# A change to a kernel

A Trainium2 kernel in raw Bass. Each change is traced through the code before it is run; then its result is given, and at the end why.

## The inputs

The reference program's inputs, by name, type and shape:

~~~text
dense_ctx: float32 [512, 16]
ids: int32 [512, 50]
tbl_0: float32 [1250, 300]
tbl_1: float32 [12500, 300]
tbl_2: float32 [1250, 300]
tbl_3: float32 [1250, 300]
tbl_4: float32 [1000, 300]
tbl_5: float32 [1000, 300]
tbl_6: float32 [1250, 300]
tbl_7: float32 [12500, 300]
tbl_8: float32 [12500, 300]
tbl_9: float32 [1250, 300]
tbl_10: float32 [1000, 300]
tbl_11: float32 [1250, 300]
tbl_12: float32 [12500, 300]
tbl_13: float32 [1000, 300]
tbl_14: float32 [1250, 300]
tbl_15: float32 [1250, 300]
tbl_16: float32 [1250, 300]
tbl_17: float32 [1250, 300]
tbl_18: float32 [1250, 300]
tbl_19: float32 [12500, 300]
tbl_20: float32 [1000, 300]
tbl_21: float32 [1000, 300]
tbl_22: float32 [1250, 300]
tbl_23: float32 [1250, 300]
tbl_24: float32 [1000, 300]
tbl_25: float32 [1000, 300]
tbl_26: float32 [1250, 300]
tbl_27: float32 [12500, 300]
tbl_28: float32 [1250, 300]
tbl_29: float32 [1000, 300]
tbl_30: float32 [1000, 300]
tbl_31: float32 [1000, 300]
tbl_32: float32 [1000, 300]
tbl_33: float32 [1000, 300]
tbl_34: float32 [1250, 300]
tbl_35: float32 [1000, 300]
tbl_36: float32 [1000, 300]
tbl_37: float32 [1250, 300]
tbl_38: float32 [1000, 300]
tbl_39: float32 [1250, 300]
tbl_40: float32 [1000, 300]
tbl_41: float32 [1000, 300]
tbl_42: float32 [1000, 300]
tbl_43: float32 [1250, 300]
tbl_44: float32 [1250, 300]
tbl_45: float32 [1250, 300]
tbl_46: float32 [1000, 300]
tbl_47: float32 [1000, 300]
tbl_48: float32 [1000, 300]
tbl_49: float32 [1000, 300]
r_label_embedding: float32 [512, 200, 300]
W_top1: float32 [216, 512]
b_top1: float32 [512]
W_top2: float32 [512, 256]
b_top2: float32 [256]
W_top3: float32 [256, 1]
L0_rec_w1: float32 [300, 8]
L0_rec_b1: float32 [8]
L0_rec_w2: float32 [8, 1]
L0_rec_w3: float32 [300, 8]
L0_rec_b3: float32 [8]
L0_rec_w4: float32 [8, 1]
L0_rec_w5: float32 [600, 300]
L0_rec_b5: float32 [300]
L0_rec_w6: float32 [300, 300]
L0_rec_b6: float32 [300]
L0_rec_w7: float32 [44850, 300]
L0_rec_b7: float32 [300]
L0_rec_w8: float32 [600, 300]
L0_rec_b8: float32 [300]
L0_rec_v: float32 [300, 4]
~~~

## The kernel

This version passes the check below. Lines that stand in the diff are not repeated here, as marked.

~~~python
from contextlib import ExitStack
import numpy as np
import concourse.bass as bass
from concourse import mybir
F32 = mybir.dt.float32
F32R = mybir.dt.float32r
I32 = mybir.dt.int32
ALU = mybir.AluOpType
ACT = mybir.ActivationFunctionType
AX = mybir.AxisListType
P = 128
B, F, E, K = 512, 50, 300, 200
T = 8
C = 4
BT = B // P
EC, ECH = 3, E // 3
CTX, H1, H2 = 16, 512, 256
KZ = K // 2
PAD = float(np.float32(-2 ** 32 + 1))
PAIRS = E * (E - 1) // 2
DG, TP = 5, 125
MIX = 2 * TP
MR = (E - MIX) // 2
TR = 2 + 2 * DG
ROUNDS = E // 2 // DG
TLAST = TR - 1
HD = E + E // 2
REP = HD - MIX
assert MR * DG == TP and ROUNDS * DG * 2 == E
TH = TR // 2
GF = 10
FG = F // GF
GR = 8
DR = 5
JR = 2
# ... lines 36 to 42 stand in the diff
    if k < 2:
        return k, None
    return (2, k - 2) if k < 2 + DG else (3, (k - 1 - DG) % DG)
def pair_order():
    p = np.arange(TP)
    row = np.stack([MIX + MR * k + p // DG if k < 2 else TP * (block(k)[0] - 2) + p for k in range(TR)])
    shift = np.stack([p % DG if k < 2 else 0 * p + block(k)[1] for k in range(TR)])
    step = DG * (1 + np.arange(ROUNDS))[:, None, None]
    i, j, n = (row + shift) + 0 * step, row + step, row + 0 * step
    there = (step - shift < E // 2) | (n < TP) | (n >= E - (E // 2 - TP))
    return i % E, j % E, there
def build(nc, a, out):
    with ExitStack() as ctx:
        def sb(name, shape, dt=F32):
            return ctx.enter_context(nc.sbuf_tensor(name, shape, dt))
        def pb(name, shape):
            return ctx.enter_context(nc.psum_tensor(name, shape, F32))
        def sem(name):
            return ctx.enter_context(nc.semaphore(name))
        stream = sb("stream", [P, GR, GF * E])
        vi, vj = (stream[:, FG, n * ROUNDS * TR * C:(n + 1) * ROUNDS * TR * C]
                  .rearrange("p (n c) -> p n c", c=C) for n in range(2))
        raw = sb("raw", [P, 2, TH * E])
# ... lines 66 to 74 stand in the diff
        flat = first[:, :, :].rearrange("p t n -> p (t n)")
        taken = [0]
        def part(n):
            taken[0] += n
            assert taken[0] <= TR * B
            return slice(taken[0] - n, taken[0])
        diag = flat[:, part(DR * 2 * P)].rearrange("p (r a n) -> p r a n", r=DR, a=2)
# ... lines 82 to 109 stand in the diff
        es = sb("es", [P, 2, F])
        pr = sb("pr", [P, 2, 2, F])
        absum = sb("absum", [P, F])
        padded = sb("padded", [P, F], I32)
        padrow = sb("padrow", [P, F])
        nmax = sb("nmax", [P, 2])
        psum_ = sb("psum_", [P, 2])
# ... lines 117 to 124 stand in the diff
        s_wa = sem("w5_w6_w8_loaded")
        s_top = sem("top_weights_loaded")
        s_gat = [sem(f"gathered_{n}") for n in range(GR)]
        s_raw = [sem(f"w7_loaded_{s}") for s in range(2)]
        s_wh = sem("w7_high_ready")
        s_wl = sem("w7_low_ready")
        s_lab = [sem(f"labels_loaded_{s}") for s in range(LR)]
        s_ident = sem("ident_ready")
        s_wsp = sem("score_weights_summed")
        s_wsc = sem("score_weights_ready")
        s_g = sem("g_ready")
        s_gp = sem("g_product_ready")
        s_jf = sem("junk_free")
        s_ajf = sem("act_junk_free")
        s_df = sem("diag_free")
        s_sc = sem("scores_ready")
        s_e1 = sem("score_exp_ready")
        s_ab = sem("abs_ready")
        s_ms = sem("mask_steps")
        s_mx = sem("max_ready")
        s_p = sem("softmax_exp_ready")
        s_rd = sem("rden_ready")
        s_d = [sem("diag1_ready"), sem("diag2_ready")]
        s_pool = sem("pools_summed")
        s_te = sem("tail_evacuated")
        s_tp = sem("tail_products")
        s_hw = sem("h_written")
        s_fi = [sem(f"first_factors_loaded_{n}") for n in range(4)]
        s_se = [sem(f"second_factors_loaded_{n}") for n in range(4)]
        s_cr = sem("cross_ready")
        s_crh = sem("cross_high_ready")
        s_cl = sem("cross_low_ready")
        s_cf = sem("cross_free")
        s_ch = sem("chain_products")
        s_che = sem("chain_evacuated")
        s_o8 = sem("o8_summed")
        s_o8t = sem("o8_taken")
        s_lu = sem("labels_used")
        s_z = sem("z_ready")
        s_zt = sem("z_taken")
        s_ml = sem("tower_products")
        s_mle = sem("tower_evacuated")
        s_out = sem("out_written")
# ... lines 168 to 180 stand in the diff
        def _(sp):
            sp.dma_start(ids[:, :, :], a["ids"].rearrange("(t p) f -> p t f", p=P)).then_inc(s_ids, 16)
            sp.dma_start(w12, a["w24"]).then_inc(s_pre, 16)
            sp.dma_start(wsw, a["w13"]).then_inc(s_pre, 16)
            sp.dma_start(vi, a["vi"]).then_inc(s_v, 16)
            sp.dma_start(vj, a["vj"]).then_inc(s_v, 16)
            sp.dma_start(w5, a["w5"].rearrange("(c p) e -> p c e", p=ECH)).then_inc(s_wa, 16)
            sp.dma_start(w6, a["w6"].rearrange("(c p) e -> p c e", p=ECH)).then_inc(s_wa, 16)
            sp.dma_start(w8[:, :, :], a["w8"].rearrange("(c p) e -> p c e", p=ECH)).then_inc(s_wa, 16)
            for n, name in enumerate(("b5", "b6", "b7", "b8")):
                sp.dma_start(brow[0:1, n, :], a[name].rearrange("(o e) -> o e", o=1)).then_inc(s_wa, 16)
            sp.dma_start(raw[:, 0, :], a["w7"][0, 0]).then_inc(s_raw[0], 16)
            def copies(ap):
# ... lines 194 to 200 stand in the diff
                at = E - MIX
                sp.dma_start(h_copies[0:at, :, bs], copies(hT[ECH - at:ECH, 2, :])).then_inc(s_hw, 16)
                sp.dma_start(h_copies[at:at + ECH, :, bs], copies(hT[:, 0, :])).then_inc(s_hw, 16)
                sp.dma_start(h_copies[at + ECH:REP, :, bs], copies(hT[0:REP - at - ECH, 1, :])).then_inc(s_hw, 16)
            def second_factors(r, n):
                if n < 2:
                    src = h_copies[bass.ds(DG * r + DG + MR * n, MR), :, :].rearrange("r a b -> (r a) b")
# ... lines 208 to 231 stand in the diff
                sp.dma_start(raw[:, s, :], src).then_inc(s_raw[s], 16)
            def round_loads(r, more):
                sp.wait_ge(s_cr, TR * (r - 1) + 2)
                second_factors(r, 0)
                second_factors(r, 1)
                w7_half(r, 1)
                sp.wait_ge(s_cr, TR * (r - 1) + 2 + DG)
                second_factors(r, 2)
                if more:
                    w7_half(r + 1, 0)
# ... lines 242 to 253 stand in the diff
            sp.dma_start(ctxT, a["ctxT"]).then_inc(s_top, 16)
            sp.dma_start(wt2, a["wt2"].rearrange("(c p) n -> p c n", p=P)).then_inc(s_top, 16)
# ... lines 256 to 267 stand in the diff
        def _(pool):
            pool.memset(ident[:, :], 0.0).then_inc(s_ident, 1)
            pool.memset(ones[:, :], 1.0).then_inc(s_ident, 1)
            pool.wait_ge(s_ident, 2)
            pool.affine_select(out=ident[:, :], in_=ident[:, :], compare_op=ALU.not_equal, fill=1.0, base=0,
                               pattern=[[-1, P]], channel_multiplier=1).then_inc(s_ident, 1)
            pool.wait_ge(s_ids, 16)
            for t in range(BT):
                for f in range(F):
                    slot, _ = group(t, f // GF)
                    if f % GF == 0:
                        n = FG * t + f // GF
                        if n == FG:
                            pool.wait_ge(s_g, 1)
                        if n >= GR:
                            pool.wait_ge(s_df, GF * (n - GR + 1) + DR)
                    at = f % GF * E
                    pool.indirect_dma_start(stream[:, slot, at:at + E], None, a[f"tbl_{f}"],
                                            bass.IndirectOffsetOnAxis(ids[:, t, f:f + 1], 0)).then_inc(s_gat[slot], 16)
            with pool.Fori(0, ROUNDS) as r:
                for s in range(2):
                    pool.wait_ge(s_wh, 2 * r + s + 1)
                    pool.tensor_tensor(w7l[:, s, :], raw[:, s, :], w7h[:, s, :].bitcast(F32), ALU.subtract)\
                        .then_inc(s_wl, 1)
        @engines.vector
        def _(dve):
            dve.memset(padrow[:, :], PAD).then_inc(s_jf, JR)
            dve.wait_ge(s_v, 32)
            dve.tensor_tensor(vi, vi, vj, ALU.mult).then_inc(s_gp, 1)
            dve.wait_ge(s_gp, 1)
            dve.tensor_reduce(g[:, :], vi, AX.X, ALU.add).then_inc(s_g, 1)
            dve.wait_ge(s_wsp, 1)
            for n in range(2):
                dve.tensor_copy(wsc[:, n, :], acc[:, n, 0:E + 1]).then_inc(s_wsc, 1)
            dve.wait_ge(s_wsc, 2)
            def score(t, grp, i, j):
                slot, _ = group(t, grp)
                f = DR * i + j
                for s in range(2):
                    dve.wait_ge(s_jf, scored(t) + 2 * (GF * grp + f) + s + 1)
# ... lines 308 to 314 stand in the diff
                dve.wait_ge(s_e1, 2 * (t + 1))
                for s in range(2):
                    dve.copy_predicated(es[:, s, :], padded[:, :], padrow[:, :]).then_inc(s_ms, 1)
                dve.wait_ge(s_ms, 4 * t + 3)
# ... lines 319 to 353 stand in the diff
                dve.scalar_tensor_tensor(xp[0:TP, k % XB, :], first[0:TP, k, :], g[0:TP, bass.ds(n, 1)],
                                         second[0:TP, place, :], ALU.mult, ALU.mult).then_inc(s_cr, 1)
            def low(r, k):
                n = TR * r + k
                dve.wait_ge(s_crh, n + 1)
                dve.tensor_tensor(crossl[0:TP, k % CR, :], xp[0:TP, k % XB, :], crossh[0:TP, k % CR, :].bitcast(F32),
                                  ALU.subtract).then_inc(s_cl, 1)
            dve.wait_ge(s_te, STEPS * BT)
            for k in range(TR):
                cross(0, k)
                if k >= AHEAD:
                    low(0, k - AHEAD)
            with dve.Fori(1, ROUNDS - 1) as r:
                for k in range(TR):
                    cross(r, k)
                    low(r if k >= AHEAD else r - 1, (k - AHEAD) % TR)
            for k in range(TLAST):
                cross(ROUNDS - 1, k)
                low(ROUNDS - 1 if k >= AHEAD else ROUNDS - 2, (k - AHEAD) % TR)
            for k in range(TLAST - AHEAD, TLAST):
                low(ROUNDS - 1, k)
            with dve.Fori(0, BT // 2) as h:
                for c in range(2 * LC):
                    if c % LC == 0:
# ... lines 378 to 391 stand in the diff
        def _(act):
            act.wait_ge(s_wsc, 2)
            def absum_of(t, grp, i, j):
                slot, _ = group(t, grp)
                f = DR * i + j
# ... lines 397 to 408 stand in the diff
                                   accum_out=psum_[:, s:s + 1]).then_inc(s_p, 1)
                act.wait_ge(s_p, 2 * (t + 1))
            def chunks(ap):
                return ap.rearrange("p (c b) -> p c b", b=P)
            def tail(t, n):
                if n:
                    act.wait_ge(s_tp, (STEPS - 1) * t + n)
                if n == 0:
                    act.wait_ge(s_pool, t + 1)
                    act.wait_ge(s_rd, t + 1)
                    for s in range(2):
# ... lines 420 to 465 stand in the diff
                act.wait_ge(s_raw[s], 16 * (r + 1))
                if not (isinstance(r, int) and r == 0):
                    act.wait_ge(s_cf, TR * r + TH * (s - 1) + CR)
                act.activation(w7h[:, s, :], raw[:, s, :], ACT.Copy).then_inc(s_wh, 1)
            def cross_high(r, k):
                n = TR * r + k
                act.wait_ge(s_cr, n + 1)
                act.wait_ge(s_cf, n + 1)
                act.activation(crossh[0:TP, k % CR, :], xp[0:TP, k % XB, :], ACT.Copy).then_inc(s_crh, 1)
            def round_(r, tiles, more):
                for k in range(tiles):
                    cross_high(r, k)
                    if k == 2:
                        high(r, 1)
                    if k == 8 and more:
                        high(r + 1, 0)
            high(0, 0)
            round_(0, TR, True)
# ... lines 484 to 514 stand in the diff
            for n in range(2):
                ins = pe.matmul(acc[:, n, 0:E + 1], w12[:, n, :], wsw[:, n, :], start=True, stop=True)
            ins.then_inc(s_wsp, 1)
            pe.wait_ge(s_ident, 3)
            pe.wait_ge(s_wa, 16 * 7)
            pe.wait_ge(s_wsc, 2)
            pe.nop().then_inc(s_df, DR)
            pe.nop().then_inc(s_cf, CR)
            pe.nop().then_inc(s_ajf, 1)
            pe.nop().then_inc(s_zt, 1)
            def weighted(t, grp, i, j, start, stop):
                slot, _ = group(t, grp)
                f = DR * i + j
                for s in range(2):
                    pe.wait_ge(s_d[s], F * t + GF * grp + f + 1)
                    ins = pe.matmul(acc[:, 2 * (t % 2) + s, 0:E], diag[:, j, s, :], stream[:, slot, bass.ds(f * E, E)],
                                    start=start, stop=stop, skip_group_check=True)
                ins.then_inc(s_df, 1)
            def tail(t, n):
                pe.wait_ge(s_te, STEPS * t + n)
                if n == 1:
                    for s in range(2):
# ... lines 537 to 553 stand in the diff
                    slot, count = group(t, grp)
                    pe.wait_ge(s_gat[slot], count)
                    if grp in (0, FG - 1):
                        for f in range(GF):
                            weighted(t, grp, f // DR, f % DR, grp == 0 and f == 0, grp > 0 and f == GF - 1)
                    else:
# ... lines 560 to 574 stand in the diff
                if k % TH == 0:
                    pe.wait_ge(s_wl, 2 * r + k // TH + 1)
                pe.wait_ge(s_cl, TR * r + k + 1)
                s, cols = k // TH, slice(k % TH * E, (k % TH + 1) * E)
                for t in range(BT):
                    bs = slice(t * P, (t + 1) * P)
                    for left, right in ((crossh, w7h), (crossh, w7l), (crossl, w7h)):
                        ins = pe.matmul(acc[:, t, 0:E], left[0:TP, k % CR, bs], right[0:TP, s, cols],
                                        start=False, stop=last and left is crossl, skip_group_check=True)
                ins.then_inc(s_cf, 1)
            with pe.Fori(0, ROUNDS - 1) as r:
                for k in range(TR):
# ... lines 587 to 634 stand in the diff
    lo, hi = np.minimum(i, j), np.maximum(i, j)
    grid = np.full((ROUNDS, TR, P), PAIRS)
    grid[:, :, 0:TP] = np.where(there, lo * (2 * E - 1 - lo) // 2 + hi - lo - 1, PAIRS)
    w7 = np.concatenate([f["L0_rec_w7"], np.zeros((1, E), np.float32)])
    d = {f"tbl_{n}": f[f"tbl_{n}"] for n in range(F)}
    halves = grid.reshape(ROUNDS, 2, TH, P).transpose(0, 1, 3, 2)
    d["w7"] = w7[halves].reshape(ROUNDS, 2, P, TH * E)
    v = np.concatenate([f["L0_rec_v"], np.zeros((1, C), np.float32)])
    for name, n in (("vi", i), ("vj", j)):
        at = np.full((ROUNDS, TR, P), E)
        at[:, :, 0:TP] = np.where(there, n, E)
        d[name] = np.ascontiguousarray(v[at.reshape(ROUNDS * TR, P).T])
    d["ids"] = f["ids"]
    d["w13"] = np.stack([np.concatenate([f[f"L0_rec_w{n}"].T, f[f"L0_rec_b{n}"][:, None]], 1) for n in (1, 3)], 1)
    d["w24"] = np.stack([np.repeat(f[f"L0_rec_w{n}"], P, 1) for n in (2, 4)], 1)
    for n in (5, 6, 8):
        d[f"w{n}"] = f[f"L0_rec_w{n}"]
    for n in (5, 6, 7, 8):
        d[f"b{n}"] = f[f"L0_rec_b{n}"]
    d["lab"] = f["r_label_embedding"].reshape(BT, P, LC, LK * E).transpose(0, 2, 1, 3).reshape(BT * LC, P, LK * E)
    d["wt1"], d["wt2"] = f["W_top1"], f["W_top2"]
    d["wt3"] = np.ascontiguousarray(f["W_top3"].reshape(2, P).T)
    d["bt1"] = np.ascontiguousarray(f["b_top1"].reshape(4, P).T)
    d["bt2"] = np.ascontiguousarray(f["b_top2"].reshape(2, P).T)
    d["ctxT"] = np.ascontiguousarray(f["dense_ctx"].T)
    return {k: np.ascontiguousarray(x) for k, x in d.items()}
def kernel(**inputs):
    import concourse.bacc as bacc
    from concourse.bass_utils import run_bass_kernel_spmd
    nc = bacc.Bacc("TRN2", target_bir_lowering=False, num_devices=1)
    arrays = layout({k: np.asarray(v) for k, v in inputs.items()})
    aps = {k: nc.dram_tensor(f"in_{k}", v.shape, mybir.dt.from_np(v.dtype), kind="ExternalInput").ap()
           for k, v in arrays.items()}
    out = nc.dram_tensor("out_y", (B, 1), F32, kind="ExternalOutput").ap()
    build(nc, aps, out)
    r = run_bass_kernel_spmd(nc, [{f"in_{k}": v for k, v in arrays.items()}], core_ids=[0])
    return r.results[0]["out_y"]
~~~

## The check

Each version is built for the chip and then run in the instruction-level simulator with its race detector on. The run must end, and the outputs must be finite and agree with the reference within bounds. A version can fail by a data race, a semaphore race, a deadlock, NaN or inf, wrong values, a read of memory that it has not written, or a refusal by the build. The simulator fills memory that was never written with NaN and refuses most reads of bytes that still belong to an earlier tile.

## Change 1, to the kernel above

~~~diff
--- before.py
+++ after.py
@@ -36,7 +36,7 @@
 XB = 4
 CR = 4
 LK = 10
-LR = 8
+LR = 10
 LC = K // LK
 assert TR % XB == 0 and TR % CR == 0 and (2 * LC) % LR == 0 and LK == GF and GF == 2 * DR and DR * 2 % JR == 0
 def block(k):
@@ -66,9 +66,8 @@
         w7h = sb("w7h", [P, 2, TH * E], F32R)
         w7l = sb("w7l", [P, 2, TH * E], F32R)
         q_sb = raw[:, 1, 0:2 * E].rearrange("p (a e) -> p a e", a=2)
-        f6s, h_sb = q_sb[:, 0, :], q_sb[:, 1, :]
         qT = raw[0:ECH, 1, 2 * E:2 * E + 2 * EC * P].rearrange("p (c b) -> p c b", c=2 * EC)
-        hT, f6T = qT[:, 0:EC, :], qT[:, EC:2 * EC, :]
+        hT = raw[0:ECH, 1, 2 * E + 2 * EC * P:2 * E + 3 * EC * P].rearrange("p (c b) -> p c b", c=EC)
         w12 = raw[0:T, 1, 0:2 * P].rearrange("p (a n) -> p a n", a=2)
         wsw = raw[0:T, 1, 2 * P:2 * P + 2 * (E + 1)].rearrange("p (a n) -> p a n", a=2)
         first = sb("first", [P, TR, B])
@@ -82,28 +81,29 @@
         wsc = flat[:, part(2 * (E + 1))].rearrange("p (a n) -> p a n", a=2)
         junk = flat[:, part(JR * E)].rearrange("p (r e) -> p r e", r=JR)
         w5 = flat[0:ECH, part(2 * EC * E)].rearrange("p (c e) -> p c e", c=2 * EC)
-        w6 = flat[0:ECH, part(EC * E)].rearrange("p (c e) -> p c e", c=EC)
-        taken[0] = 0
-        wt1 = flat[0:KZ, part(2 * H1)].rearrange("p (c n) -> p c n", c=2)
-        wt1c = flat[0:CTX, part(H1)]
-        ctxT = flat[0:CTX, part(B)]
+        w6 = flat[0:ECH, TR * B - EC * E:TR * B].rearrange("p (c e) -> p c e", c=EC)
+        second = sb("second", [P, 4, B])
+        flat2 = second[:, :, :].rearrange("p t n -> p (t n)")
+        taken[0] = LK * E
+        wt1 = flat2[0:KZ, 0:2 * H1].rearrange("p (c n) -> p c n", c=2)
+        wt1c, ctxT = flat2[0:CTX, 2 * H1:3 * H1], flat2[0:CTX, 3 * H1:3 * H1 + B]
         wt2 = flat[:, part(4 * H2)].rearrange("p (c n) -> p c n", c=4)
         wt3, bt1, bt2 = flat[:, part(2)], flat[:, part(4)], flat[:, part(2)]
-        f7s = flat[:, part(E)]
-        f7T = flat[0:ECH, part(EC * P)].rearrange("p (c b) -> p c b", c=EC)
         zT = flat[0:KZ, part(2 * P)].rearrange("p (c b) -> p c b", c=2)
-        h1T = flat[:, part(4 * P)].rearrange("p (c b) -> p c b", c=4)
-        h2T = flat[:, part(2 * P)].rearrange("p (c b) -> p c b", c=2)
-        y_sb = flat[0:1, part(B)]
+        h12 = flat[:, part(6 * P)]
+        h1T = h12[:, 0:4 * P].rearrange("p (c b) -> p c b", c=4)
+        h2T = h12[:, 4 * P:6 * P].rearrange("p (c b) -> p c b", c=2)
         z, o8 = flat[:, part(K)], flat[:, part(E)]
-        second = sb("second", [P, 4, B])
+        f7s = h12[:, 0:E]
+        f7T = h12[0:ECH, E:E + EC * P].rearrange("p (c b) -> p c b", c=EC)
         crossh = sb("crossh", [P, CR, B], F32R)
         crossl = sb("crossl", [P, CR, B], F32R)
         w8 = sb("w8", [ECH, 2 * EC, E])
-        o6 = sb("o6", [P, BT, E])
+        f6T = sb("f6T", [ECH, EC, B])
         g = sb("g", [P, ROUNDS * TR])
         ident = sb("ident", [P, P])
         brow = sb("brow", [1, 4, E])
+        y_sb = brow[0:1, 0:2, :].rearrange("p n e -> p (n e)")[:, 0:B]
         ones = sb("ones", [1, P])
         ids = sb("ids", [P, BT, F], I32)
         sa = sb("sa", [P, 2, F])
@@ -117,8 +117,7 @@
         rden = sb("rden", [P, 2, 2])
         acc = pb("acc", [P, BT, 512])
         xp = pb("xp", [P, XB, 512])
-        po8 = xp[:, XB - 1, :]
-        ajunk = po8[:, 0:E]
+        ajunk = xp[:, XB - 1, 0:E]
         s_ids = sem("ids_loaded")
         s_pre = sem("pool_weights_loaded")
         s_v = sem("v_loaded")
@@ -168,13 +167,19 @@
         h_plain = nc.dram_tensor("h_plain", (HD, B), F32, kind="Internal").ap()
         h_copies = nc.dram_tensor("h_copies", (REP, DG, B), F32, kind="Internal").ap()
         engines = ctx.enter_context(nc.Block())
+        def labels(n):
+            if n < GR:
+                return stream[:, n, :]
+            return (raw[:, :, :].rearrange("p s n -> p (s n)") if n == GR else flat)[:, 0:LK * E]
         def scored(t):
             return 2 * F * t
         def group(t, n):
             n = FG * t + n
             return n % GR, 16 * GF * (n // GR + 1)
         HWRITES = 6
-        STEPS = 7
+        STEPS = 4
+        TSTEPS = 5
+        TOPS = 7
         CHUNKS = BT * LC
         AHEAD = 2
         @engines.sync
@@ -194,7 +199,7 @@
                 return ap.unsqueeze(1).broadcast_to([ap.shape[0], DG, ap.shape[1]])
             for t in range(BT):
                 bs = slice(t * P, (t + 1) * P)
-                sp.wait_ge(s_te, STEPS * t + 4)
+                sp.wait_ge(s_te, STEPS * t + 3)
                 sp.dma_start(h_plain[0:E, bs].rearrange("(c p) b -> p c b", p=ECH), hT).then_inc(s_hw, 16)
                 sp.dma_start(h_plain[E:E + ECH, bs], hT[:, 0, :]).then_inc(s_hw, 16)
                 sp.dma_start(h_plain[E + ECH:HD, bs], hT[0:HD - E - ECH, 1, :]).then_inc(s_hw, 16)
@@ -208,24 +213,25 @@
                 else:
                     src = h_plain[bass.ds(DG * r + DG + TP * (n - 2), TP), :]
                 sp.dma_start(second[0:TP, n, :], src).then_inc(s_se[n], 16)
-            def first_factors(k):
+            def first_factors(k, count=1):
                 n, shift = block(k)
                 if k < 2:
                     src = bass.AP(h_plain.tensor, (MIX + MR * k) * B, [[B, MR], [B, DG], [1, B]])
+                    sp.dma_start(first[0:TP, k, :], src).then_inc(s_fi[n], 16)
                 else:
-                    src = h_plain[TP * (n - 2) + shift:TP * (n - 1) + shift, :]
-                sp.dma_start(first[0:TP, k, :], src).then_inc(s_fi[n], 16)
+                    src = bass.AP(h_plain.tensor, (TP * (n - 2) + shift) * B, [[B, TP], [B, count], [1, B]])
+                    sp.dma_start(first[0:TP, k:k + count, :], src).then_inc(s_fi[n], 16)
             sp.wait_ge(s_hw, 16 * HWRITES * BT)
-            sp.wait_ge(s_tp, (STEPS - 1) * (BT - 1) + 4)
-            for n, k in ((0, 0), (1, 1), (2, 2)):
+            for n in range(2):
+                first_factors(n)
                 second_factors(0, n)
-                first_factors(k)
+            first_factors(2, DG)
+            second_factors(0, 2)
             sp.wait_ge(s_te, STEPS * BT)
             sp.dma_start(raw[:, 1, :], a["w7"][0, 1]).then_inc(s_raw[1], 16)
-            for k in range(3, TR):
-                first_factors(k)
-                if k == DG:
-                    second_factors(0, 3)
+            first_factors(2 + DG, DG - 1)
+            first_factors(TR - 1)
+            second_factors(0, 3)
             def w7_half(r, s):
                 sp.wait_ge(s_wl, 2 * r + s - 1)
                 src = a["w7"][r, s] if isinstance(r, int) else a["w7"][bass.ds(r, 1), s, :, :].rearrange("r p n -> (r p) n")
@@ -242,12 +248,14 @@
                 sp.wait_ge(s_cr, TR * r)
                 second_factors(r, 3)
             w7_half(1, 0)
-            for r in range(1, LR + 1):
+            for r in range(1, GR + 1):
                 round_loads(r, True)
-                sp.dma_start(stream[:, r - 1, :], a["lab"][r - 1]).then_inc(s_lab[r - 1], 16)
-            with sp.Fori(LR + 1, ROUNDS - 1) as r:
+                sp.dma_start(labels(r - 1), a["lab"][r - 1]).then_inc(s_lab[r - 1], 16)
+            with sp.Fori(GR + 1, ROUNDS - 1) as r:
                 round_loads(r, True)
             round_loads(ROUNDS - 1, False)
+            sp.wait_ge(s_wl, 2 * ROUNDS)
+            sp.dma_start(labels(GR), a["lab"][GR]).then_inc(s_lab[GR], 16)
             sp.wait_ge(s_cr, TR * (ROUNDS - 1) + TLAST)
             sp.dma_start(wt1, a["wt1"][0:K, :].rearrange("(c p) n -> p c n", p=KZ)).then_inc(s_top, 16)
             sp.dma_start(wt1c, a["wt1"][K:K + CTX, :]).then_inc(s_top, 16)
@@ -256,12 +264,13 @@
             sp.dma_start(wt3, a["wt3"]).then_inc(s_top, 16)
             sp.dma_start(bt1, a["bt1"]).then_inc(s_top, 16)
             sp.dma_start(bt2, a["bt2"]).then_inc(s_top, 16)
+            sp.dma_start(labels(GR + 1), a["lab"][GR + 1]).then_inc(s_lab[GR + 1], 16)
             with sp.Fori(1, CHUNKS // LR) as r:
                 for s in range(LR):
                     sp.wait_ge(s_lu, LR * (r - 1) + s + 1)
-                    sp.dma_start(stream[:, s, :], a["lab"][bass.ds(LR * r + s, 1), :, :].rearrange("c p n -> (c p) n"))\
+                    sp.dma_start(labels(s), a["lab"][bass.ds(LR * r + s, 1), :, :].rearrange("c p n -> (c p) n"))\
                       .then_inc(s_lab[s], 16)
-            sp.wait_ge(s_mle, 4 * BT)
+            sp.wait_ge(s_mle, TSTEPS * BT)
             sp.dma_start(out.rearrange("b o -> o b"), y_sb).then_inc(s_out, 16)
             sp.wait_ge(s_out, 16)
         @engines.gpsimd
@@ -308,7 +317,7 @@
                     dve.scalar_tensor_tensor(junk[:, s, :], stream[:, slot, bass.ds(f * E, E)], 1.0,
                                              wsc[:, s, 0:E], ALU.mult, ALU.mult,
                                              accum_out=sa[:, s, bass.ds(GF * grp + f, 1)]).then_inc(s_jf, 1)
-            def softmax(t):
+            def maximum(t):
                 dve.wait_ge(s_ab, t + 1)
                 dve.tensor_scalar(padded[:, :], absum[:, :], 0.0, None, ALU.is_equal).then_inc(s_ms, 1)
                 dve.wait_ge(s_ms, 4 * t + 1)
@@ -319,35 +328,48 @@
                 dve.tensor_reduce(nmax[:, :], es[:, :, :], AX.X, ALU.max).then_inc(s_ms, 1)
                 dve.wait_ge(s_ms, 4 * t + 4)
                 dve.tensor_scalar(nmax[:, :], nmax[:, :], -1.0, None, ALU.mult).then_inc(s_mx, 1)
+            def denominator(t):
                 dve.wait_ge(s_p, 2 * (t + 1))
                 dve.reciprocal(rden[:, t % 2, :], psum_[:, :]).then_inc(s_rd, 1)
-            for t in range(-1, BT):
+            for grp in range(FG):
+                slot, count = group(0, grp)
+                dve.wait_ge(s_gat[slot], count)
+                with dve.Fori(0, 2) as i:
+                    for j in range(DR):
+                        score(0, grp, i, j)
+            maximum(0)
+            denominator(0)
+            dve.wait_ge(s_ident, 3)
+            def first_diag(t, grp, i, j):
+                f = GF * grp + DR * i + j
+                dve.wait_ge(s_df, F * t + f + 1)
+                dve.tensor_scalar(diag[:, j, 0, :], ident[:, :], pr[:, t % 2, 0, bass.ds(f, 1)], None,
+                                  ALU.mult).then_inc(s_d[0], 1)
+            for t in range(BT):
                 for grp in range(FG):
                     if t + 1 < BT:
                         slot, count = group(t + 1, grp)
                         dve.wait_ge(s_gat[slot], count)
-                    if t < 0:
+                    if t + 1 == BT or grp + 1 < FG:
                         with dve.Fori(0, 2) as i:
                             for j in range(DR):
-                                score(0, grp, i, j)
+                                first_diag(t, grp, i, j)
+                                if t + 1 < BT:
+                                    score(t + 1, grp, i, j)
                         continue
-                    if t == 0:
-                        dve.wait_ge(s_ident, 3)
-                    with dve.Fori(0, 2) as i:
-                        for j in range(DR):
-                            f = GF * grp + DR * i + j
-                            dve.wait_ge(s_df, F * t + f + 1)
-                            dve.tensor_scalar(diag[:, j, 0, :], ident[:, :], pr[:, t % 2, 0, bass.ds(f, 1)], None,
-                                              ALU.mult).then_inc(s_d[0], 1)
-                            if t + 1 < BT:
-                                score(t + 1, grp, i, j)
-                if t + 1 < BT:
-                    softmax(t + 1)
+                    for f in range(GF):
+                        first_diag(t, grp, f // DR, f % DR)
+                        if f < DR:
+                            score(t + 1, grp, 0, 2 * f)
+                            score(t + 1, grp, 0, 2 * f + 1)
+                        if f == DR:
+                            maximum(t + 1)
+                    denominator(t + 1)
             def cross(r, k):
                 n, place = TR * r + k, block(k)[0]
                 if k in (0, 1, 2, 2 + DG):
                     if isinstance(r, int) and r == 0:
-                        dve.wait_ge(s_fi[place], 16 * (1 if k < 2 else DG))
+                        dve.wait_ge(s_fi[place], 16 * (2 if place == 3 else 1))
                     dve.wait_ge(s_se[place], 16 * (r + 1))
                 if not (isinstance(r, int) and r == 0 and k < XB):
                     dve.wait_ge(s_cl, n - XB + 1)
@@ -378,14 +400,13 @@
                         t = 2 * h + c // LC
                         dve.wait_ge(s_o8, t + 1)
                         dve.wait_ge(s_zt, t + 1)
-                        dve.tensor_tensor(o8[:, :], po8[:, 0:E], o6[:, bass.ds(t, 1), :].rearrange("p t e -> p (t e)"),
-                                          ALU.add).then_inc(s_o8t, 1)
+                        dve.tensor_copy(o8, acc[:, bass.ds(t, 1), 0:E].rearrange("p t e -> p (t e)")).then_inc(s_o8t, 1)
                         dve.wait_ge(s_o8t, t + 1)
                     dve.wait_ge(s_lab[c % LR], 16 * (2 * LC // LR * h + c // LR + 1))
                     for k in range(LK):
-                        sl = stream[:, c % LR, k * E:(k + 1) * E]
+                        sl = labels(c % LR)[:, k * E:(k + 1) * E]
                         col = c % LC * LK + k
-                        ins = dve.tensor_tensor_reduce(sl, sl, o8[:, :], 1.0, 0.0, ALU.mult, ALU.add,
+                        ins = dve.tensor_tensor_reduce(sl, sl, o8, 1.0, 0.0, ALU.mult, ALU.add,
                                                        z[:, col:col + 1])
                     ins.then_inc(s_lu, 1)
         @engines.scalar
@@ -397,12 +418,13 @@
                 act.wait_ge(s_ajf, F * t + GF * grp + f + 1)
                 act.activation(ajunk, stream[:, slot, bass.ds(f * E, E)], ACT.Abs,
                                accum_out=absum[:, bass.ds(GF * grp + f, 1)]).then_inc(s_ajf, 1)
-            def softmax(t):
+            def exponentials(t):
                 act.wait_ge(s_ajf, F * (t + 1) + 1)
                 act.nop().then_inc(s_ab, 1)
                 act.wait_ge(s_jf, scored(t + 1) + JR)
                 for s in range(2):
                     act.activation(es[:, s, :], sa[:, s, :], ACT.Exp, bias=wsc[:, s, E:E + 1]).then_inc(s_e1, 1)
+            def softmax(t):
                 act.wait_ge(s_mx, t + 1)
                 for s in range(2):
                     act.activation(pr[:, t % 2, s, :], es[:, s, :], ACT.Exp, bias=nmax[:, s:s + 1],
@@ -420,46 +442,55 @@
                         ins = act.activation(q_sb[:, s, :], acc[:, 2 * (t % 2) + s, 0:E], ACT.Copy,
                                              scale=rden[:, t % 2, s:s + 1])
                 elif n == 1:
-                    if t:
-                        act.wait_ge(s_hw, 16 * HWRITES * t)
                     for s in range(2):
                         ins = act.activation(qT[:, EC * s:EC * (s + 1), :], chunks(xp[0:ECH, s, 0:EC * P]), ACT.Copy)
                 elif n == 2:
-                    ins = act.activation(h_sb, xp[:, 2, 0:E], ACT.Copy)
+                    if t:
+                        act.wait_ge(s_hw, 16 * HWRITES * t)
+                    ins = act.activation(hT, chunks(xp[0:ECH, 2, 0:EC * P]), ACT.Copy)
                 elif n == 3:
-                    ins = act.activation(hT, chunks(xp[0:ECH, 0, 0:EC * P]), ACT.Copy)
-                elif n == 4:
-                    ins = act.activation(f6s, xp[:, 1, 0:E], ACT.Copy)
-                elif n == 5:
-                    ins = act.activation(f6T, chunks(xp[0:ECH, 0, 0:EC * P]), ACT.Copy)
-                elif n == 6:
-                    ins = act.activation(o6[:, t, :], xp[:, 2, 0:E], ACT.Copy)
+                    ins = act.activation(f6T[:, :, t * P:(t + 1) * P], chunks(xp[0:ECH, 1, 0:EC * P]), ACT.Copy)
                 ins.then_inc(s_te, 1)
-            for t in range(-1, BT):
+            def second_diag(t, grp, i, j):
+                f = GF * grp + DR * i + j
+                act.wait_ge(s_df, F * t + f + 1)
+                act.activation(diag[:, j, 1, :], ident[:, :], ACT.Copy,
+                               scale=pr[:, t % 2, 1, bass.ds(f, 1)]).then_inc(s_d[1], 1)
+            for grp in range(FG):
+                slot, count = group(0, grp)
+                act.wait_ge(s_gat[slot], count)
+                with act.Fori(0, 2) as i:
+                    for j in range(DR):
+                        absum_of(0, grp, i, j)
+            exponentials(0)
+            softmax(0)
+            act.wait_ge(s_ident, 3)
+            for t in range(BT):
                 if t >= 1:
                     tail(t - 1, 0)
                 for grp in range(FG):
                     if t + 1 < BT:
                         slot, count = group(t + 1, grp)
                         act.wait_ge(s_gat[slot], count)
-                        if t >= 0:
-                            act.wait_ge(s_ms, 4 * (t + 1))
-                    with act.Fori(0, 2) as i:
-                        for j in range(DR):
-                            f = GF * grp + DR * i + j
-                            if t >= 0:
-                                act.wait_ge(s_df, F * t + f + 1)
-                                act.wait_ge(s_ident, 3)
-                                act.activation(diag[:, j, 1, :], ident[:, :], ACT.Copy,
-                                               scale=pr[:, t % 2, 1, bass.ds(f, 1)]).then_inc(s_d[1], 1)
-                            if t + 1 < BT:
-                                absum_of(t + 1, grp, i, j)
-                    if t >= 1:
+                        act.wait_ge(s_ms, 4 * (t + 1))
+                    if t + 1 == BT or grp + 1 < FG:
+                        with act.Fori(0, 2) as i:
+                            for j in range(DR):
+                                second_diag(t, grp, i, j)
+                                if t + 1 < BT:
+                                    absum_of(t + 1, grp, i, j)
+                    else:
+                        for f in range(GF):
+                            if f == DR:
+                                exponentials(t + 1)
+                            if f == DR + 3:
+                                softmax(t + 1)
+                            second_diag(t, grp, f // DR, f % DR)
+                            if f < DR:
+                                absum_of(t + 1, grp, 0, 2 * f)
+                                absum_of(t + 1, grp, 0, 2 * f + 1)
+                    if t >= 1 and grp + 1 < STEPS:
                         tail(t - 1, grp + 1)
-                if t >= 1:
-                    tail(t - 1, FG + 1)
-                if t + 1 < BT:
-                    softmax(t + 1)
             for n in range(STEPS):
                 tail(BT - 1, n)
             def high(r, s):
@@ -484,31 +515,28 @@
             with act.Fori(1, ROUNDS - 1) as r:
                 round_(r, TR, True)
             round_(ROUNDS - 1, TLAST, False)
-            def chain(t):
-                act.activation(f7s, acc[:, bass.ds(t, 1), 0:E].rearrange("p t e -> p (t e)"), ACT.Copy).then_inc(s_che, 1)
+            act.wait_ge(s_cf, TR * (ROUNDS - 1) + TLAST + CR)
+            for t in range(BT):
+                if t:
+                    act.wait_ge(s_o8, t)
+                act.activation(f7s, acc[:, t, 0:E], ACT.Copy).then_inc(s_che, 1)
                 act.wait_ge(s_ch, t + 1)
-                act.activation(f7T, chunks(xp[0:ECH, 0, 0:EC * P]), ACT.Copy).then_inc(s_che, 1)
-            def tower(t):
-                act.wait_ge(s_ml, 4 * t + 1)
-                act.activation(zT, chunks(xp[0:KZ, 0, 0:2 * P]), ACT.Copy).then_inc(s_mle, 1)
-                act.wait_ge(s_top, 16 * 7)
-                act.wait_ge(s_ml, 4 * t + 2)
+                act.activation(f7T, chunks(xp[0:ECH, XB - 1, 0:EC * P]), ACT.Copy).then_inc(s_che, 1)
+            act.wait_ge(s_top, 16 * TOPS)
+            with act.Fori(0, BT) as t:
+                for c in range(2):
+                    act.wait_ge(s_ml, TSTEPS * t + c + 1)
+                    act.activation(zT[:, c, :], xp[0:KZ, 0, c * P:(c + 1) * P], ACT.Copy).then_inc(s_mle, 1)
+                act.wait_ge(s_ml, TSTEPS * t + 3)
                 for m in range(4):
                     ins = act.activation(h1T[:, m, :], xp[:, 1, m * P:(m + 1) * P], ACT.Relu, bias=bt1[:, m:m + 1])
                 ins.then_inc(s_mle, 1)
-                act.wait_ge(s_ml, 4 * t + 3)
+                act.wait_ge(s_ml, TSTEPS * t + 4)
                 for m in range(2):
                     ins = act.activation(h2T[:, m, :], xp[:, 2, m * P:(m + 1) * P], ACT.Relu, bias=bt2[:, m:m + 1])
                 ins.then_inc(s_mle, 1)
-                act.wait_ge(s_ml, 4 * t + 4)
-                act.activation(y_sb[:, bass.ds(t * P, P)], xp[0:1, 0, 0:P], ACT.Copy).then_inc(s_mle, 1)
-            act.wait_ge(s_cf, TR * (ROUNDS - 1) + TLAST + CR)
-            chain(0)
-            with act.Fori(0, BT - 1) as t:
-                act.wait_ge(s_o8, t + 1)
-                chain(t + 1)
-                tower(t)
-            tower(BT - 1)
+                act.wait_ge(s_ml, TSTEPS * t + 5)
+                act.activation(y_sb[:, bass.ds(t * P, P)], xp[0:1, 3, 0:P], ACT.Copy).then_inc(s_mle, 1)
         @engines.tensor
         def _(pe):
             pe.wait_ge(s_pre, 32)
@@ -537,17 +565,13 @@
                         for c in range(EC):
                             ins = pe.transpose(xp[0:ECH, s, c * P:(c + 1) * P], q_sb[:, s, c * ECH:(c + 1) * ECH],
                                                ident[:, :])
-                elif n in (3, 5):
-                    src = h_sb if n == 3 else f6s
-                    for c in range(EC):
-                        ins = pe.transpose(xp[0:ECH, 0, c * P:(c + 1) * P], src[:, c * ECH:(c + 1) * ECH], ident[:, :])
                 else:
-                    bank, row, left, right = {2: (2, 0, qT, w5), 4: (1, 1, hT, w6), 6: (2, 3, f6T, w8)}[n]
-                    count = 2 * EC if n == 2 else EC
-                    pe.matmul(xp[:, bank, 0:E], ones[:, :], brow[:, row, :], start=True, stop=False)
-                    for c in range(count):
-                        ins = pe.matmul(xp[:, bank, 0:E], left[:, c, :], right[:, c, :], start=False,
-                                        stop=c == count - 1)
+                    bank, row, left, right, count = (2, 0, w5, qT, 2 * EC) if n == 2 else (1, 1, w6, hT, EC)
+                    for m in range(EC):
+                        ms, to = slice(m * ECH, (m + 1) * ECH), xp[0:ECH, bank, m * P:(m + 1) * P]
+                        pe.matmul(to, brow[:, row, ms], ones[:, :], start=True, stop=False)
+                        for c in range(count):
+                            ins = pe.matmul(to, left[:, c, ms], right[:, c, :], start=False, stop=c == count - 1)
                 ins.then_inc(s_tp, 1)
             for t in range(BT):
                 for grp in range(FG):
@@ -560,15 +584,12 @@
                         with pe.Fori(0, 2) as i:
                             for j in range(DR):
                                 weighted(t, grp, i, j, False, False)
-                    if t >= 1:
+                    if t >= 1 and grp + 1 < STEPS:
                         tail(t - 1, grp + 1)
                 pe.wait_ge(s_df, F * (t + 1) + DR)
                 pe.nop().then_inc(s_pool, 1)
-                if t >= 1:
-                    tail(t - 1, STEPS - 1)
             for n in range(1, STEPS):
                 tail(BT - 1, n)
-            pe.wait_ge(s_te, STEPS * BT)
             for t in range(BT):
                 pe.matmul(acc[:, t, 0:E], ones[:, :], brow[:, 2, :], start=True, stop=False, skip_group_check=True)
             def multiply(r, k, last=False):
@@ -587,48 +608,50 @@
                     multiply(r, k)
             for k in range(TLAST):
                 multiply(ROUNDS - 1, k, last=k + 1 == TLAST)
-            def chain(t):
+            for t in range(BT):
                 pe.wait_ge(s_che, 2 * t + 1)
                 for c in range(EC):
-                    ins = pe.transpose(xp[0:ECH, 0, c * P:(c + 1) * P], f7s[:, c * ECH:(c + 1) * ECH], ident[:, :])
+                    ins = pe.transpose(xp[0:ECH, XB - 1, c * P:(c + 1) * P], f7s[:, c * ECH:(c + 1) * ECH], ident[:, :])
                 ins.then_inc(s_ch, 1)
+                pe.matmul(acc[:, t, 0:E], ones[:, :], brow[:, 3, :], start=True, stop=False, skip_group_check=True)
+                for c in range(EC):
+                    pe.matmul(acc[:, t, 0:E], f6T[:, c, t * P:(t + 1) * P], w8[:, c, :], start=False, stop=False,
+                              skip_group_check=True)
                 pe.wait_ge(s_che, 2 * t + 2)
-                if not isinstance(t, int):
-                    pe.wait_ge(s_o8t, t)
                 for c in range(EC):
-                    ins = pe.matmul(po8[:, 0:E], f7T[:, c, :], w8[:, EC + c, :], start=c == 0, stop=c == EC - 1)
+                    ins = pe.matmul(acc[:, t, 0:E], f7T[:, c, :], w8[:, EC + c, :], start=False, stop=c == EC - 1,
+                                    skip_group_check=True)
                 ins.then_inc(s_o8, 1)
-            def tower(t):
-                pe.wait_ge(s_lu, LC * (t + 1))
+            pe.wait_ge(s_top, 16 * TOPS)
+            with pe.Fori(0, BT) as t:
                 for c in range(2):
-                    ins = pe.transpose(xp[0:KZ, 0, c * P:(c + 1) * P], z[:, c * KZ:(c + 1) * KZ], ident[:, :])
+                    pe.wait_ge(s_lu, LC * t + (c + 1) * LC // 2)
+                    pe.transpose(xp[0:KZ, 0, c * P:(c + 1) * P], z[:, c * KZ:(c + 1) * KZ], ident[:, :]).then_inc(s_ml, 1)
+                    if c == 0:
+                        for m in range(4):
+                            ms = slice(m * P, (m + 1) * P)
+                            pe.matmul(xp[:, 1, ms], wt1c[:, ms], ctxT[:, bass.ds(t * P, P)], start=m == 0, stop=False,
+                                      skip_group_check=True)
+                    else:
+                        pe.wait_ge(s_ml, TSTEPS * t + 2)
+                        pe.nop().then_inc(s_zt, 1)
+                    pe.wait_ge(s_mle, TSTEPS * t + c + 1)
+                    for m in range(4):
+                        ms = slice(m * P, (m + 1) * P)
+                        ins = pe.matmul(xp[:, 1, ms], wt1[:, c, ms], zT[:, c, :], start=False, stop=c == 1,
+                                        skip_group_check=True)
                 ins.then_inc(s_ml, 1)
-                pe.wait_ge(s_ml, 4 * t + 1)
-                pe.nop().then_inc(s_zt, 1)
-                pe.wait_ge(s_mle, 4 * t + 1)
-                pe.wait_ge(s_top, 16 * 7)
-                for m in range(4):
-                    ms = slice(m * P, (m + 1) * P)
-                    for c in range(2):
-                        pe.matmul(xp[:, 1, ms], wt1[:, c, ms], zT[:, c, :], start=c == 0, stop=False)
-                    ins = pe.matmul(xp[:, 1, ms], wt1c[:, ms], ctxT[:, bass.ds(t * P, P)], start=False, stop=True)
-                ins.then_inc(s_ml, 1)
-                pe.wait_ge(s_mle, 4 * t + 2)
+                pe.wait_ge(s_mle, TSTEPS * t + 3)
                 for m in range(2):
                     for c in range(4):
                         ins = pe.matmul(xp[:, 2, m * P:(m + 1) * P], wt2[:, c, m * P:(m + 1) * P], h1T[:, c, :],
                                         start=c == 0, stop=c == 3)
                 ins.then_inc(s_ml, 1)
-                pe.wait_ge(s_mle, 4 * t + 3)
+                pe.wait_ge(s_mle, TSTEPS * t + 4)
                 for c in range(2):
-                    ins = pe.matmul(xp[0:1, 0, 0:P], wt3[:, c:c + 1], h2T[:, c, :], start=c == 0, stop=c == 1)
+                    ins = pe.matmul(xp[0:1, 3, 0:P], wt3[:, c:c + 1], h2T[:, c, :], start=c == 0, stop=c == 1)
                 ins.then_inc(s_ml, 1)
-                pe.wait_ge(s_mle, 4 * t + 4)
-            chain(0)
-            with pe.Fori(0, BT - 1) as t:
-                chain(t + 1)
-                tower(t)
-            tower(BT - 1)
+                pe.wait_ge(s_mle, TSTEPS * t + 5)
 def layout(inputs):
     f = {k: np.ascontiguousarray(v) for k, v in inputs.items()}
     i, j, there = pair_order()
~~~

### Trace

1. Hunks in order.
- `LR` 8 to 10, so ten `s_lab` semaphores.
- `hT` moves to its own columns of `raw[:, 1]`.
- `w6` moves to the end of `flat`; `wt1`, `wt1c`, `ctxT` move to `second`; the top carve starts at 3000; `f7s`, `f7T` alias `h12`; `o6` goes, `f6T` comes; `y_sb` aliases `brow`.
- `po8` goes; `labels(n)` is added; `STEPS` 4, `TSTEPS` 5, `TOPS` 7.
- SP: `s_te` +3 for h; `first_factors` batched; label slots in `raw` and `flat`.
- DVE and ACT: softmax split and moved into a tile's last group; o8 copied from `acc`.
- ACT and PE: four-step tail with transposed outputs; chain run before the tower; five-step tower.

2. Sizes. `flat` has 12*512 = 6144 columns. First carve: diag 1280, wsc to 1882, junk to 2482, w5 to 4282; `w6` is 5244..6144, disjoint. Second carve: 3000, wt2 to 4024, biases to 4032, zT to 4288, h12 to 5056, z to 5256, o8 to 5556. `second` holds 2048 columns: 1024 + 512 + 512. `hT` is raw columns 1368..1752 of 1800; `qT` ends at 1368.

3. Does SBUF still fit? In bytes: stream 96000, three 14400 buffers 43200, first 24576, second and crossh/crossl 24576, w8 7200, f6T 6144, g 1440, ident 512, brow 4800, ones 512, ids 800, sa and es 800, pr 800, absum/padded/padrow 600, small ones 32: 211992. Rounding rows to 32 bytes adds 168: 212160. The Trainium skill puts usable space near 208 KiB, 212992. It fits by several hundred bytes, a thin margin.

4. Tail counts. PE increments `s_tp` for n = 1..3, and ACT waits `(STEPS - 1) * t + n` = 3t+n. ACT increments `s_te` four times; PE waits 4t+n. Tile 0: te 1 (q), tp 1, te 2 (qT), tp 2, te 3 (hT), tp 3, te 4. Loops emit tail n = 1, 2, 3 at grp 0, 1, 2 on both engines. SP waits 4t+3, exactly hT evacuated.

5. Can hT be overwritten too early? The `s_hw` wait moved from n=1 to n=2, but n=1 now writes only `qT`, which DMA never reads. PE's read of tile t-1's hT in n=3 precedes ACT's passed wait for tp 3t. Banks: n=1 uses 0 and 1, n=2 uses 2, n=3 uses 1 after te 4t+3, past ACT's bank 1 read at te 4t+2.

6. Operands: `pe.matmul(to, brow[:, row, ms], ones[:, :]` is [1,100] by [1,128] to [100,128]; `w5[:, c, ms]` by `qT` gives h transposed. Three groups share a bank but run to completion one after another; a later start clears bits, not finished data, as the Trainium skill's PSUM page states. Row 1 is b6 for n=3.

7. Does the split softmax deadlock? In tile t, grp 4, DVE runs diag 0..4 with scores 0..9, diag 5, then `maximum(t + 1)`. ACT after diag 0..4 and all ten abs runs `exponentials`, needing DVE's scores, which need only the earlier weighted products. DVE's diag 5 needs product 0 of the group, whose ACT diag is already issued. ACT diags 5..7 need products 0..2; ACT's `softmax` at f = 8 needs `s_mx`, after DVE diag 5 only. Every edge points backwards. The last tile takes the Fori path without scores.

8. Buffers there: nmax is rewritten by `maximum(t+1)` after `denominator(t)` waited `s_p`. pr's other half was last read by tile t-1's diags, before `s_mx`. absum's next write waits `s_ms` 4(t+1), the four increments of `maximum(t)`. rden half (t+1)%2 is rewritten after `s_p` 2(t+2), behind ACT's `tail(t-1, 0)`.

9. SP's removed `s_tp` wait: does an early `first_factors` clobber w6? Before `s_te` 16 only tiles 0..6 (columns 0..3584) are written. Those hold diag, wsc, junk and part of w5, all finished once the last hT exists. w6 lies in tiles 10 and 11, loaded after `sp.wait_ge(s_te, STEPS * BT)`.
Shifts: `block` gives 0..4 for k=2..6, 1..4 for k=7..10, 0 for k=11; the batched source row is base+p+c, matching. `s_fi[2]` gets 16, `s_fi[3]` 32, as DVE waits.

10. PE's removed `s_te` wait: `acc` was last read by ACT's `tail(3, 0)`, te 13, awaited by PE's `tail(3, 1)`. DVE's cross writes to `xp` keep their te 16 wait. f6T's readers come after `s_che`, later on ACT.

11. Labels. Slots 0..7 load in rounds 1..8 as stream. Slot 8 overlays raw after `s_wl` 60, when the Pool has read raw, and Pool waited on `s_wh` for ACT's reads. Slot 9 overlays flat 0..3000 after `s_cr` 359, the last cross. Round loop: 80/10 = 8; DVE waits 16*(4h + c//10 + 1), with c = 0, 10, 39 giving 1, 2, 4 for h=0, and 8 at the end of h=1. SP refills after the slot's own `s_lu`.
The top weights in `second` also follow `s_cr` 359; seven DMAs make 112.

12. Chain. t=0: ACT copies acc[0] to f7s (che 1), PE transposes to bank 3, then starts acc[0] with b8. That overwrite follows che 1, so f7 is already out. Adding f6T by w8[0..2] and f7T by w8[3..5] gives o8. For t=1 ACT waits `s_o8` 1 before reusing f7s; t=3 likewise 3. DVE copies bank t after `s_o8` t+1, while PE works in another bank. f7s lands in tiles 8 and 9 of `first`, past the `s_cf` wait, which implies `s_cl` and hence all crosses.

13. Tower. `s_lu` 20t+10 covers z columns 0..99, then 20t+20 the rest. `s_ml` goes 5t+1, +2, +3, +4, +5; `s_mle` likewise, and each wait matches. Does start=False for m = 1..3 add stale data? The m=0 start cleared the whole bank's bits over all quadrants, so they overwrite; later products accumulate. Transpose c=1 into bank 0 follows `s_mle` 5t+1, past ACT's read. `s_zt` rises after both transposes, guarding z, and through `s_lu` also o8. h1T's first write comes behind PE's last f7T read.

14. y_sb takes brow columns 0..512 of rows 0 and 1, b5 and b6, last read in the tails; b7 and b8 start at 600. SP waits `s_mle` 20 before storing.

15. No fault emerges. The riskiest new access is label slot 8 over `raw`, closed by `sp.wait_ge(s_wl, 2 * ROUNDS)`; next is the w6 placement, closed by the `s_te` wait. The residual risk is the SBUF margin and an unseen line. The forecast is a pass.

Verdict before the run: it passes the check (chance of passing: 84 in 100).

### Result

The version passed the check.

## Why change 1 passed

A near version deadlocked:

~~~text
DeadlockException: Deadlock detected!
simulate(): machine quiescent with 30 timeline(s) still parked — deadlock:
  core 0 I-10025: parked on SemWait { wait: SyncWait { sync_type: semaphore, id: 158, ant_name: Some("cross_low_ready"), wait_mode: sem_ge_reg, wait_value: None, wait_reg: Some("PE_tmp_10022") }, receive_overhead_ns: 29 }
  core 0 I-1044: parked on SemWait { wait: SyncWait { sync_type: semaphore, id: 115, ant_name: Some("w7_high_ready"), wait_mode: sem_ge_reg, wait_value: None, wait_reg: Some("Pool_tmp_1041") }, receive_overhead_ns: 35 }
[cut]
~~~

From that version to this one (the hunks that bear on the fault; 4 others are left out):

~~~diff
--- before.py
+++ after.py
@@ -370,5 +370,5 @@
                 if k in (0, 1, 2, 2 + DG):
                     if isinstance(r, int) and r == 0:
-                        dve.wait_ge(s_fi[place], 16 * (1 if k < 2 else DG))
+                        dve.wait_ge(s_fi[place], 16 * (2 if place == 3 else 1))
                     dve.wait_ge(s_se[place], 16 * (r + 1))
                 if not (isinstance(r, int) and r == 0 and k < XB):
~~~

The easiest place to break was the DMA count behind the `first` tiles. The change batches `first_factors`: `first_factors(2, DG)` is one DMA, so `s_fi[2]` gets 16. `first_factors(2 + DG, DG - 1)` and `first_factors(TR - 1)` are two, so `s_fi[3]` gets 32. The rule comes from the code: each DMA carries `.then_inc(s_fi[n], 16)`. The passing version waits `16 * (2 if place == 3 else 1)`, which matches.

The near version kept `16 * (1 if k < 2 else DG)`, 80 for places 2 and 3, which one or two DMAs never reach. DVE would stop in `cross(0, 2)`, before `low(0, 0)`, since AHEAD is 2. So `s_cl` stays 0 and PE parks on `cross_low_ready`, as printed. ACT's `cross_high(0, 2)` lacks its third `s_cr`, so `high(0, 1)` never runs and the Pool parks on `w7_high_ready`, also printed. DVE's own wait is not in the uncut part of the message; that it parks there follows from the 80 it waits for and the 16 that `s_fi[2]` gets. The other four differing hunks are not printed here, and nothing is claimed about them. Behaviour on a chip: not run.

The trace in hindsight. The forecast was right. Step 9 decided it: "`s_fi[2]` gets 16, `s_fi[3]` 32, as DVE waits" is exactly the count the near version missed, though step 15 ranked label slot 8 as the riskiest access instead. Recounted: SBUF 211992 bytes plus 168 is 212160, several hundred bytes under about 208 KiB; `s_cr` ends at 348 + 11 = 359; `s_top` reaches 7 * 16 = 112; `s_mle` reaches 5 * 4 = 20. One detail of step 12 is false: `f7s` is columns 4288..4588, tile 8 alone, and it is `f7T`, 4588..4972, that spans tiles 8 and 9; the `s_cf` wait covers both, so the conclusion stands. The pass settles for the checker the SBUF margin in step 3, the split softmax in step 7 and the shared-bank start in step 13; it says nothing about the chip.

To carry over. When several DMAs are merged into one, recount every wait on their semaphore: where each DMA carries `.then_inc(..., 16)`, the total is 16 times the number of DMAs issued, not the number of tiles filled.
